# Sharing the C multiplication of the state scan between GpSimd and VectorE, with the matching change to how carried states are saved

A Trainium2 kernel in raw Bass, reviewed for correctness before it was run.

## The reference

~~~python
import numpy as np
import jax
import jax.numpy as jnp
def _softmax(x, axis=-1):
    return jax.nn.softmax(x, axis=axis)
def _gelu(x):
    return jax.nn.gelu(x, approximate=True)
def _silu(x):
    return jax.nn.silu(x)
def _sigmoid(x):
    return jax.nn.sigmoid(x)
def _layernorm(x, axis=-1, eps=1e-05):
    m = jnp.mean(x, axis=axis, keepdims=True)
    v = jnp.var(x, axis=axis, keepdims=True)
    return (x - m) / jnp.sqrt(v + eps)
def _scatter_add(tgt, idx, src, axis=0):
    return tgt.at[idx].add(src)
def _segment_sum(src, seg, n):
    return jax.ops.segment_sum(src, seg, n)
kernel_name = 'mk_macaron_d1_jaxref_r2_d80416'
def setup_inputs(seed: int=0):
    np.random.seed(seed)
    _w = jnp.asarray
    def _L0_attn_setup():
        import jax, jax.numpy as jnp
        import numpy as np
        BSZ, T, D, N, R = (2, 1024, 1024, 16, 128)
        key = jax.random.key(seed)
        ks = jax.random.split(key, 5)
        x = jax.random.normal(ks[0], (BSZ, T, D), dtype=jnp.float32)
        W_xproj = jax.random.normal(ks[1], (R + 2 * N, D), dtype=jnp.float32) * 0.02
        W_dt = jax.random.normal(ks[2], (D, R), dtype=jnp.float32) * 0.02
        b_dt = jnp.exp(jax.random.uniform(ks[3], (D,), minval=np.log(0.001), maxval=np.log(0.1)).astype(jnp.float32))
        A_log = jax.random.normal(ks[4], (D, N), dtype=jnp.float32) * 0.01
        D_param = jnp.ones((D,), dtype=jnp.float32)
        return {'x': x, 'W_xproj': W_xproj, 'W_dt': W_dt, 'b_dt': b_dt, 'A_log': A_log, 'D_param': D_param}
    _L0_attn_in = _L0_attn_setup()
    def _L0_ffn_setup():
        import jax, jax.numpy as jnp
        import numpy as np
        TOPK = 4
        key = jax.random.key(seed)
        k_x, k_a, k_b, k_w, k_bias = jax.random.split(key, 5)
        b, s, h, j, a, r = (4, 1024, 1024, 1024, 64, 16)
        x = jax.random.normal(k_x, (b, s, h), dtype=jnp.float32)
        A = jax.random.normal(k_a, (a, r, h), dtype=jnp.float32) * 0.02
        B = jax.random.normal(k_b, (a, j, r), dtype=jnp.float32) * 0.02
        W = jax.random.normal(k_w, (j, h), dtype=jnp.float32) * 0.02
        bias = jax.random.normal(k_bias, (j,), dtype=jnp.float32) * 0.02
        return {'x': x, 'A': A, 'B': B, 'W': W, 'bias': bias}
    _L0_ffn_in = _L0_ffn_setup()
    _d = {'L0_attn_x': _L0_attn_in['x'], 'L0_attn_W_xproj': _L0_attn_in['W_xproj'], 'L0_attn_W_dt': _L0_attn_in['W_dt'], 'L0_attn_b_dt': _L0_attn_in['b_dt'], 'L0_attn_A_log': _L0_attn_in['A_log'], 'L0_attn_D_param': _L0_attn_in['D_param'], 'L0_ffn_A': _L0_ffn_in['A'], 'L0_ffn_B': _L0_ffn_in['B'], 'L0_ffn_W': _L0_ffn_in['W'], 'L0_ffn_bias': _L0_ffn_in['bias']}
    _x0 = _d['L0_attn_x']
    _d['L0_attn_x'] = jax.random.normal(jax.random.fold_in(jax.random.key(seed), 1), (2, 2048, 1024), dtype=_x0.dtype)
    del _x0
    return _d
def reference(L0_attn_x, L0_attn_W_xproj, L0_attn_W_dt, L0_attn_b_dt, L0_attn_A_log, L0_attn_D_param, L0_ffn_A, L0_ffn_B, L0_ffn_W, L0_ffn_bias):
    def _L0_attn_ref(x, W_xproj, W_dt, b_dt, A_log, D_param):
        import jax, jax.numpy as jnp
        import numpy as np
        BSZ, T, D, N, R = (2, 1024, 1024, 16, 128)
        r = W_dt.shape[1]
        n = A_log.shape[1]
        xz = jnp.einsum('btd,rd->btr', x, W_xproj)
        delta_r = xz[..., :r]
        B_mat = xz[..., r:r + n]
        C_mat = xz[..., r + n:]
        delta = jax.nn.softplus(jnp.einsum('btr,dr->btd', delta_r, W_dt) + b_dt)
        A = -jnp.exp(A_log)
        dA = jnp.exp(delta[..., None] * A)
        Bu = delta[..., None] * B_mat[:, :, None, :] * x[..., None]
        def step(h, inp):
            dA_t, Bu_t, C_t = inp
            h = dA_t * h + Bu_t
            y = jnp.sum(h * C_t[:, None, :], axis=-1)
            return (h, y)
        h0 = jnp.zeros((x.shape[0], x.shape[2], n), dtype=Bu.dtype)
        _, ys = jax.lax.scan(step, h0, (dA.swapaxes(0, 1), Bu.swapaxes(0, 1), C_mat.swapaxes(0, 1)))
        y = ys.swapaxes(0, 1)
        return y + x * D_param
    def _L0_ffn_ref(x, A, B, W, bias):
        import jax, jax.numpy as jnp
        import numpy as np
        TOPK = 4
        vecs = jnp.einsum('arh,bsh->bsar', A, x)
        arrows = jnp.linalg.norm(vecs, axis=-1)
        _, idx = jax.lax.top_k(arrows, TOPK)
        routes = jax.nn.one_hot(idx, arrows.shape[-1], dtype=x.dtype).sum(-2) / TOPK
        v = jnp.einsum('bsa,bsar->bsr', routes, vecs)
        delta = jnp.einsum('bsa,ajr,bsr->bsj', routes, B, v)
        base = jnp.einsum('bsh,jh->bsj', x, W) + bias
        return base + delta
    x = L0_attn_x
    x = x + 0.5 * _L0_ffn_ref(_layernorm(x, axis=-1), L0_ffn_A, L0_ffn_B, L0_ffn_W, L0_ffn_bias)
    x = x + _L0_attn_ref(_layernorm(x, axis=-1), L0_attn_W_xproj, L0_attn_W_dt, L0_attn_b_dt, L0_attn_A_log, L0_attn_D_param)
    x = x + 0.5 * _L0_ffn_ref(_layernorm(x, axis=-1), L0_ffn_A, L0_ffn_B, L0_ffn_W, L0_ffn_bias)
    return x
_drawn_inputs = setup_inputs
def setup_inputs(seed=0):
    import zlib
    import numpy as np
    out = dict(_drawn_inputs(seed))
    spreads = {'L0_attn_D_param': (1.0, 0.2)}
    factors = {'L0_attn_b_dt': 5.578, 'L0_attn_A_log': 8.0, 'L0_ffn_A': 3.11, 'L0_ffn_bias': 3.66}
    for name, (base, spread) in spreads.items():
        noise = np.random.default_rng([zlib.crc32(name.encode()), seed]).standard_normal(out[name].shape)
        drawn = base * np.exp(spread * noise) if base else spread * noise
        out[name] = jnp.asarray(drawn.astype(out[name].dtype))
    for name, factor in factors.items():
        out[name] = (out[name] * factor).astype(out[name].dtype)
    return out
~~~

## The kernel before

This version passed the check below.

Parts that the change does not touch are left out, as marked.

~~~python
import concourse.bass as bass
from concourse import mybir
from contextlib import ExitStack
P = 128
TOPK = 4
EPS = 1e-5
X_SCALE = 1024.0
V_SCALE = 2.0 ** -21
NH = 4
NPR = 3
NXT = 3
AHEAD = 10
LEAD = 14
MIX_END = 48
SCAN0 = 3
SCAN1 = 60
SIZES = ((2, 2, 4, 4, 4), (4, 4, 4, 2, 2))
class Unit:
    def __init__(self, u, kind, n):
        self.u, self.kind, self.p, self.h = u, kind, u % 2, u // 2
        self.w = n if kind == 1 else None
        self.v = n if kind == 2 else None
        self.slots = []
        self.block0, self.block1 = 0, 0
        self.sums = [[] for _ in range(18)]
        self.zs = {}
        self.after = None
        self.f1s, self.f2s, self.z_end = 0, 0, 0
class Chunk:
    def __init__(self, q, fresh, rows, tiles, row0, tile0):
        self.q, self.fresh, self.rows = q, fresh, rows
        self.width = rows * P
        self.parts = 4 // rows
        self.row0, self.row1 = row0, row0 + rows
        self.tile0, self.tile1 = tile0, tile0 + tiles
        self.group0, self.group1 = 4 * self.tile0, 4 * self.tile1
def chunks(KD):
    out, row, tile = [], 0, 0
    for sizes in SIZES:
        for n, rows in enumerate(sizes):
            c = Chunk(len(out), n == 0, rows, KD * rows // 4, row, tile)
            out.append(c)
            row, tile = c.row1, c.tile1
    return out
def plan(NF, CH):
    NGRP = CH[-1].group1
    NSL = NGRP + 3
    chunk_of_row = [c for c in CH for _ in range(c.rows)]
    first_tile = {c.tile0: c for c in CH}
    slot_unit, first = {}, 0
    for u in range(SCAN0, SCAN1):
        last = (u + 1 - SCAN0) * NGRP // (SCAN1 - SCAN0)
        for n in range(first, last):
            slot_unit[n] = (u, n - first)
        first = last
    for n in range(3):
        slot_unit[NGRP + n] = (SCAN1, n)
    us, w, v = [], 0, 0
    for u in range(2 * NF):
        mixed = (u - LEAD + 1) * (NF - LEAD) // (MIX_END - LEAD) + LEAD
        ready = v < NF and slot_unit[chunk_of_row[v].group1 + 2][0] <= u - 2
        if w < NF and (u < LEAD or w < mixed or not ready):
            us.append(Unit(u, 1, w)); w += 1
        else:
            assert ready, u
            us.append(Unit(u, 2, v)); v += 1
    for a in us[SCAN0:SCAN1]:
        a.block0 = (a.u - SCAN0) * 4 * NGRP // (SCAN1 - SCAN0)
        a.block1 = (a.u + 1 - SCAN0) * 4 * NGRP // (SCAN1 - SCAN0)
    us[SCAN1].block0, us[SCAN1].block1 = 4 * NGRP, 4 * NSL
    f1_at = [a.u for a in us if a.kind == 1]
    for n in range(NSL):
        us[slot_unit[n][0]].slots.append(n)
    for G in range(NGRP):
        due = 4 * G + 10
        a = next(a for a in us[SCAN0:] if due < a.block1)
        third = (due - a.block0) * 18 // (a.block1 - a.block0) - 1
        a.sums[11 if third in (12, 13) else max(third, 0)].append(G)
    NTL = CH[-1].tile1
    prev = (0, 0)
    for t in range(NTL):
        ready_at = f1_at[first_tile[t].row1 - 1] + 2 if t in first_tile else 0
        late_u, late_i = slot_unit[max(4 * t - AHEAD, 0)]
        at = (max(prev[0] + 1, ready_at), 0)
# ... lines 85 to 89 left out
        elif t > 2:
            u, i = slot_unit[4 * t - 6]
            assert at <= ((u, 0) if i == 0 else (u, 1) if i < 3 else (u + 1, 0)), (t, at)
        us[at[0]].zs[at[1]] = t
        prev = at
# ... lines 95 to 102 left out
def build(nc, x, AT, BT, WT, bias, WxT, WdtT, b_dt, A_log, D_par, out):
    f32, f16, bf16, i32 = mybir.dt.float32, mybir.dt.float16, mybir.dt.bfloat16, mybir.dt.int32
    ALU, ACT, AX = mybir.AluOpType, mybir.ActivationFunctionType, mybir.AxisListType
    RMAX = bass.bass_isa.ReduceOp.max
    BSZ, T, D = x.shape
    KD = D // P
    R16 = 16
    NE = AT.shape[1] // R16
    NS = 16
    NN = 4
    NJ = P // NN
    RX = WdtT.shape[0]
    NX = WxT.shape[1]
    NTOK = BSZ * T
    NF = NTOK // P
    CT = 4 * P
    HF = D // 2
    KB = KD // 2
    CH = chunks(KD)
    NGRP = CH[-1].group1
    NTL = CH[-1].tile1
# ... lines 124 to 128 left out
    x2_d = nc.dram_tensor("x2_scratch", (NTOK, D), f32, kind="Internal").ap()
    xnT_d = nc.dram_tensor("xnT_scratch", (NTOK, D), f32, kind="Internal").ap()
    yT_d = nc.dram_tensor("yT_scratch", (NTOK, D), f32, kind="Internal").ap()
    dr_d = nc.dram_tensor("delta_rank_scratch", (NTOK, P), f32, kind="Internal").ap()
    bc_d = nc.dram_tensor("bc_scratch", (2 * NS, NTOK), f32, kind="Internal").ap()
    bi_d = nc.dram_tensor("bias_scratch", (3, D), bf16, kind="Internal").ap()
    dd_d = nc.dram_tensor("delta_scratch", (NTL * 2 * P, CT), f32, kind="Internal").ap()
# ... lines 136 to 138 left out
    US = plan(NF, CH)
    ctx = ExitStack()
    with ctx:
        def sb(name, shape, dt=f32):
            return ctx.enter_context(nc.sbuf_tensor(name, shape, dt))
        def sem(name):
            return ctx.enter_context(nc.semaphore(name))
# ... lines 146 to 204 left out
        def pb(name, shape, dt=f32):
            return ctx.enter_context(nc.psum_tensor(name, shape, dt))
# ... lines 207 to 246 left out
        block = ctx.enter_context(nc.Block())
        def channels_at(t):
            c = chunk_of_tile[t]
            return (t - c.tile0) * c.parts
        def column(i, part):
            return 16 * (channels_at(i // 16) + part) + i % 16
        def by_part(slot, t):
            return xt[:, slot, :].rearrange("p (u k t) -> p k u t", k=chunk_of_tile[t].parts, t=P)
        def split(a, c):
            return a.rearrange("p (k t) -> p k t", t=c.width)
        def block_at(a, twentieths):
            return a.block0 + (twentieths * (a.block1 - a.block0) + 10) // 20
        @block.sync
        def _(sp):
# ... lines 261 to 284 left out
            def load_y(b, a):
                if b.kind == 2:
# ... lines 287 to 289 left out
                    src = yT_d[row:row + P, :].rearrange("p (k t) -> p k t", t=P)
                    sp.dma_start(auxy, src).then_inc(s_ldy, 16)
            def load_x(b, a):
                sp.wait_ge(s_stx[b.p], b.h * 16)
                sp.wait_ge(s_xn2, a.f1s - (a.kind == 1))
                row = (b.w if b.kind == 1 else b.v) * P
                sp.dma_start(xin[:, b.p, :], (x_r if b.kind == 1 else x2_d)[row:row + P, :]).then_inc(s_ldx[b.p], 16)
            def pair_of(t, what, h):
                rows = dd_d[(2 * t + what) * P:(2 * t + what + 1) * P, :].rearrange("(j s) t -> j (s t)", s=4)
                return rows[:, 2 * h * CT:2 * (h + 1) * CT].unsqueeze(1).broadcast_to([NJ, NN, 2 * CT])
            def spread_delta(t, h):
                n = 2 * t + h
                sp.wait_ge(s_std, 32 * (t + 1))
                sp.wait_ge(s_dA, max(16 * (t - 1) - (2 if h else 0) + (16 if h else 0), 0) if n >= NPR else 0)
                dst = Dr[:, 2 * (n % NPR):2 * (n % NPR) + 2, :].rearrange("p s t -> p (s t)")
                sp.dma_start(dst, pair_of(t, 0, h)).then_inc(s_ldd[n % NPR], 16)
            def spread_inputs(t, h):
                n = 2 * t + h
                sp.wait_ge(s_std, 32 * (t + 1))
                sp.wait_ge(s_bm, (8 * (t - 1) if h == 0 else 8 * t - 1) if n >= NPR else 0)
                dst = Ur[:, 2 * (n % NPR):2 * (n % NPR) + 2, :].rearrange("p s t -> p (s t)")
                sp.dma_start(dst, pair_of(t, 1, h)).then_inc(s_ldu[n % NPR], 16)
            def spread_b(c, g):
                sp.wait_ge(s_stp, 32 * c.row1)
                sp.wait_ge(s_bm, 2 * (c.group0 - 4 + g + 1) if c.q else 0)
                src = bc_d[NN * g:NN * (g + 1), c.row0 * P:c.row1 * P].unsqueeze(0).broadcast_to([NJ, NN, c.width])
                sp.dma_start(Br[:, g, 0:c.width], src).then_inc(s_ldb[g], 16)
            def spread_c(c, g):
                sp.wait_ge(s_stp, 32 * c.row1)
                sp.wait_ge(s_cm, c.group0 - 4 + g + 1 if c.q else 0)
                src = bc_d[NS + NN * g:NS + NN * (g + 1), c.row0 * P:c.row1 * P]
                sp.dma_start(Cr[:, g, 0:c.width], src.unsqueeze(0).broadcast_to([NJ, NN, c.width])).then_inc(s_ldc[g], 16)
            def load_ranks(c):
                sp.wait_ge(s_stp, 32 * c.row1)
                sp.wait_ge(s_z, c.tile0)
                sp.dma_start(pieces(drT[:, 0:c.width]), dr_u[:, c.row0:c.row1, :]).then_inc(s_ldr, 16)
            def blocks_of(d, t):
                c, k = chunk_of_tile[t], channels_at(t)
# ... lines 328 to 330 left out
            def load_tile(t):
                sp.wait_ge(s_stn, 16 * chunk_of_tile[t].row1)
                sp.wait_ge(s_du, max(t - NXT + 2, 0))
                slot = t % (NXT - 1)
# ... lines 335 to 341 left out
            def turn(a, y_done):
                for part in range(2):
                    sp.wait_ge(s_u, a.u * 2 + 1 + part)
                    if part == 0:
                        sp.wait_ge(s_yT, 2 * y_done)
                    src = un2[:, part, :, :].rearrange("p k q -> p (k q)")
                    sp.dma_start_transpose(uT[:, part, :, :], src).then_inc(s_uc[part], 16)
            def loads(a, lo, hi):
                if a.u < SCAN0 or a.u > SCAN1:
# ... lines 351 to 373 left out
            def unit(l, a, b):
                late = l if l and l.kind == 1 else None
                ranks_due(a, 1)
                loads(a, 0, 2)
# ... lines 378 to 399 left out
                sp.wait_ge(s_res, a.u * 2 + 2)
                dst = (x2_d if a.kind == 1 else out_r)[(a.w if a.kind == 1 else a.v) * P:, :][0:P, :]
                sp.dma_start(dst, xin[:, a.p, :]).then_inc(s_stx[a.p], 16)
                loads(a, 18, 20)
                if b and 0 in b.zs:
# ... lines 405 to 409 left out
                        spread_delta(0, h)
            for l, a in zip([None] + US, US):
                unit(l, a, a.after)
            for n in range(2):
                sp.wait_ge(s_stx[n], 16 * NF)
        @block.gpsimd
        def _(pool):
            pool.memset(idf[:, :], 0.0).then_inc(s_idz, 1)
            pool.memset(idh[:, :], 0.0).then_inc(s_idz, 1)
            pool.wait_ge(s_idz, 2)
            for m in (idf, idh):
                pool.affine_select(out=m[:, :], in_=m[:, :], compare_op=ALU.not_equal, fill=1.0, base=0,
                                   pattern=[[-1, P]], channel_multiplier=1).then_inc(s_id, 1)
            pool.memset(onesb[:, :], 1.0).then_inc(s_id, 1)
            def largest(n):
                pool.wait_ge(s_amx, (1, 3, 2)[n])
                pool.partition_all_reduce(amr[:, n:n + 1], amm[:, n:n + 1], P, RMAX).then_inc(s_amr, 1)
            def low(w, k, src):
                return pool.tensor_tensor(w[:, 1, k, :], src, w[:, 0, k, :], ALU.subtract)
            def times_b(G):
                t, g = G // 4, G % 4
                c = chunk_of_tile[t]
                pool.wait_ge(s_e, max(G - NH + 1, 0))
                pool.wait_ge(s_ldb[g], 16 * (c.q + 1))
                b = Br[:, g, 0:c.width].unsqueeze(1)
                h = split(Hr[:, G % NH, :, :].rearrange("p s t -> p (s t)"), c)
                pair = [(2 * t + h) % NPR for h in range(2)]
                if g in (1, 2) and pair[0] < pair[1]:
                    u = split(Ur[:, 2 * pair[0]:2 * pair[0] + 4, :].rearrange("p s t -> p (s t)"), c)
                    pool.tensor_tensor(h, u, b.broadcast_to([P, 4 * c.parts, c.width]), ALU.mult).then_inc(s_bm, 2)
                    return
                for half in range(2):
                    pool.wait_ge(s_ldu[pair[half]], 16 * ((2 * t + half) // NPR + 1))
                    n = 2 * c.parts
                    u = split(Ur[:, 2 * pair[half]:2 * pair[half] + 2, :].rearrange("p s t -> p (s t)"), c)
                    pool.tensor_tensor(h[:, half * n:half * n + n, :], u, b.broadcast_to([P, n, c.width]),
                                       ALU.mult).then_inc(s_bm, 1)
            def times_c(G):
                g = G % 4
                c = chunk_of_tile[G // 4]
                pool.wait_ge(s_sv, G + 1)
                pool.wait_ge(s_ldc[g], 16 * (c.q + 1))
                h = split(Hr[:, G % NH, :, :].rearrange("p s t -> p (s t)"), c)
                by_c = Cr[:, g, 0:c.width].unsqueeze(1).broadcast_to([P, 4 * c.parts, c.width])
                pool.tensor_tensor(h, h, by_c, ALU.mult).then_inc(s_cm, 1)
            largest(0)
            for k in range(KD - NB5, KD):
                pool.wait_ge(s_scA, k + 1 - (KD - NB5))
                low(wA, k, stA[:, k, :]).then_inc(s_loAp, 1)
            largest(2)
            largest(1)
            for k in range(KB, KD):
                pool.wait_ge(s_scB, k + 1 - KB)
                low(wB, k, stB[:, k, :] if k < NB5 else stB2[:, k - NB5, :]).then_inc(s_loBp, 1)
            times_b(0)
            times_b(1)
            for G in range(NGRP):
                if G + 2 < NGRP:
                    times_b(G + 2)
                times_c(G)
        @block.tensor
        def _(pe):
            pe.wait_ge(s_id, 3)
            def blocks(dst, src, sem_done, idt):
                for k in range(KB):
                    last = nc.tensor.transpose(dst[:, k * P:(k + 1) * P], src(k), idt)
                last.then_inc(sem_done, 1)
            def product(dst, lhs, w, nb, third, first, stop):
                if third < 2:
                    for k in range(third * KB, (third + 1) * KB):
                        for wb in range(2):
                            last = nc.tensor.matmul(dst, lhs[:, 0, k, :], w[:, wb, k, nb * HF:(nb + 1) * HF],
                                                    start=(first and k == 0 and wb == 0), stop=False)
                else:
                    for k in range(KD):
                        last = nc.tensor.matmul(dst, lhs[:, 1, k, :], w[:, 0, k, nb * HF:(nb + 1) * HF],
                                                start=False, stop=(stop and k == KD - 1))
                return last
            def norm_blocks(b, half):
                if half == 0:
                    pe.wait_ge(s_xn, b.u + 1)
                if half == 0:
                    pe.wait_ge(s_u, b.u * 2)
                blocks(ptn[half], lambda k: xn[:, (half * KB + k) * P:(half * KB + k + 1) * P], s_xT, idf[:, :])
            def y_blocks(b, half):
                if half == 0:
                    pe.wait_ge(s_ldy, b.v * 16 + 16)
                else:
                    pe.wait_ge(s_u, b.u * 2)
                blocks(pty[half], lambda k: auxy[:, half * KB + k, :], s_yT, idf[:, :])
            def first_experts(b):
# ... lines 501 to 514 left out
                for nb in range(2):
                    for k in range(KD):
                        if k >= KD - NB5:
                            pe.wait_ge(s_loAp, k + 1 - (KD - NB5))
                        last = nc.tensor.matmul(pv[:, nb, :], xT[:, 0, k, :], wA[:, 1, k, nb * HF:(nb + 1) * HF],
                                                start=False, stop=(k == KD - 1))
                    last.then_inc(s_vec, 1)
            def first_base(a):
                pe.wait_ge(s_bsc, 1)
                for nb in range(2):
                    nc.tensor.matmul(po[:, nb, :], onesb[:, :], brow[:, nb * HF:(nb + 1) * HF], start=True, stop=False)
                for k in range(KD):
                    pe.wait_ge(s_hiW, k + 1)
                    for part in range(2):
                        for nb in range(2):
                            nc.tensor.matmul(po[:, nb, :], xT[:, part, k, :], wW[:, 0, k, nb * HF:(nb + 1) * HF],
                                             start=False, stop=False)
                for k in range(KD):
# ... lines 533 to 536 left out
            def experts(b, nb, third):
                if nb == 0 and third != 1:
                    pe.wait_ge(s_xhi, b.u * 2 + 2)
                    pe.wait_ge(s_xlo, b.u * 2 + (1 if third == 0 else 2))
                last = product(pv[:, nb, :], xT, wA, nb, third, True, True)
                if third == 2:
                    last.then_inc(s_vec, 1)
            def base(a, nb, third):
                if a.u == 0:
# ... lines 546 to 552 left out
            def first_routed(a):
# ... lines 554 to 561 left out
                for k in range(KD):
# ... lines 563 to 566 left out
                    for nb in range(2):
                        last = nc.tensor.matmul(po[:, nb, :], uT[:, 0, k, :], wB[:, 1, k, nb * HF:(nb + 1) * HF],
                                                start=False, stop=(k == KD - 1))
                        if k == KD - 1:
                            last.then_inc(s_out, 1)
            def routed(a, nb, third):
                if a.u == 0:
# ... lines 574 to 579 left out
                if third == 2:
                    last.then_inc(s_out, 1)
            def scan_blocks(l, half):
                if half == 0:
# ... lines 584 to 587 left out
            def scan_products(a, l, y):
# ... lines 589 to 595 left out
                for k in range(KD):
                    last = nc.tensor.matmul(pj[:, 0:NX], auxs3[:, k, :], wx[:, k, :], start=(k == 0), stop=(k == KD - 1))
                last.then_inc(s_pj, 1)
            def turn_products(l):
                pe.wait_ge(s_pk, l.w + 1)
                nc.tensor.transpose(pj[:, 2 * P:3 * P], pjs[:, 0:P], idf[:, :])
                nc.tensor.transpose(pj[0:NX - P, 3 * P:4 * P], pjs[:, P:NX], idf[:, :]).then_inc(s_pq, 1)
            def z(a, pos):
# ... lines 604 to 611 left out
                for n in range(c.parts):
                    last = nc.tensor.matmul(split(pz, c)[:, n, :], wdt[:, (k + n) * P:(k + n + 1) * P],
                                            drT[:, 0:c.width], start=True, stop=True)
                last.then_inc(s_z, 1)
            def states(a, third):
                for G in a.sums[third]:
                    sum_states(G)
            def sum_states(G):
# ... lines 620 to 625 left out
                for n in range(c.parts):
                    for s in range(4):
                        last = nc.tensor.matmul(split(py[32 * s:32 * s + 32, :], c)[:, n, :], Em[:, :], h[:, c.parts * s + n, :],
                                                start=(g == 0 and n == 0), stop=(g == 3 and n == c.parts - 1),
                                                tile_position=(0, 32 * s))
                last.then_inc(s_e, 1)
            def unit(l, a, b):
                late = l if l and l.kind == 1 else None
# ... lines 634 to 698 left out
        def _(act):
            act.preload_act_table_set("natural_log_exp_and_others")
            def weights_b(lo, hi):
                for k in range(lo, hi):
                    weight(wB, k, stB[:, k, :] if k < NB5 else stB2[:, k - NB5, :], 1, s_hiB, s_scB if k >= KB else None)
            def weight(w, k, src, col, s_hi, s_scaled=None):
                nc.scalar.activation(w[:, 0, k, :], src, ACT.Identity, scale=sc[:, col:col + 1]).then_inc(s_hi, 1)
                if s_scaled:
                    nc.scalar.activation(src, src, ACT.Identity, scale=sc[:, col:col + 1]).then_inc(s_scaled, 1)
            def refine(ln, scale_col):
                t = lnb[ln]
# ... lines 710 to 734 left out
            def high(b, half):
                act.wait_ge(s_xT, b.u * 2 + 1 + half)
                nc.scalar.activation(xT[:, 0, half * KB:(half + 1) * KB, :].rearrange("p k t -> p (k t)"), ptn[half],
                                     ACT.Copy).then_inc(s_xhi, 1)
            def squares(b, nb):
                act.wait_ge(s_vec, b.u * 2 + 1 + nb)
# ... lines 741 to 753 left out
            def scan_input_copies(l, half):
                act.wait_ge(s_nT, l.w * 2 + 1 + half)
                if half == 0:
                    act.wait_ge(s_stp, l.w * 32)
                nc.scalar.activation(auxs[:, half * HF:(half + 1) * HF], pt[:, :], ACT.Copy).then_inc(s_nc, 1)
            def projections(l):
                act.wait_ge(s_pj, l.w + 1)
                nc.scalar.activation(pjs, pj[:, 0:NX], ACT.Copy).then_inc(s_pk, 1)
            def projection_copies(l):
                act.wait_ge(s_pq, l.w + 1)
                act.wait_ge(s_stn, l.w * 16 + 16)
                nc.scalar.activation(drs, pj[:, 2 * P:3 * P], ACT.Copy)
                nc.scalar.activation(bcs[0:2 * NS, :], pj[0:2 * NS, 3 * P:4 * P], ACT.Copy)
                act.drain().then_inc(s_pc, 1)
            def magnitudes(a, pos):
                if pos not in a.zs:
                    return
                t = a.zs[pos]
                c, k = chunk_of_tile[t], channels_at(t)
                act.wait_ge(s_z, t + 1)
                act.wait_ge(s_std, 32 * t)
                for n in range(c.parts):
                    src, bias_k = split(pz, c)[:, n, :], bdt[:, k + n:k + n + 1]
                    nc.scalar.activation(split(dd[:, 0, :], c)[:, n, :], src, ACT.Abs, bias=bias_k)
                    nc.scalar.activation(split(dd[:, 1, :], c)[:, n, :], src, ACT.Relu, bias=bias_k)
            def softplus(a, pos):
                if pos not in a.zs:
                    return
                t = a.zs[pos]
                act.drain()
                nc.scalar.activation(dd[:, 0, :], dd[:, 0, :], ACT.Exp, scale=-1.0)
                act.drain()
                nc.scalar.activation(pz, dd[:, 0, :], ACT.Ln, bias=1.0).then_inc(s_l, 1)
            def delta_copy(a, pos):
                if pos in a.zs:
                    act.wait_ge(s_du, a.zs[pos] + 1)
                    nc.scalar.activation(dd[:, 0, :], pz, ACT.Copy).then_inc(s_dc, 1)
            def delta_out(a, pos):
                if pos not in a.zs:
                    return
                t = a.zs[pos]
                act.wait_ge(s_dc, t + 1)
                for n in range(2):
                    dst = dd_d[(2 * t + n) * P:(2 * t + n + 1) * P, :].rearrange("(i s) c -> s i c", s=4)
                    act.dma_start(dst, dd[:, n, :]).then_inc(s_std, 16)
            def keep_last(G):
                act.wait_ge(s_sc, 4 * G + 4)
                c, k, g = chunk_of_tile[G // 4], channels_at(G // 4), G % 4
                src = split(Hr[:, G % NH, :, :].rearrange("p s t -> p (s t)"), c)[:, :, c.width - 1]
                dst = hst[:, 16 * k:16 * (k + c.parts)].rearrange("p (k c) -> p k c", c=16)[:, :, 4 * g:4 * g + 4]
                nc.scalar.activation(dst, src.rearrange("p (s k) -> p k s", s=4), ACT.Copy).then_inc(s_sv, 1)
            def decay(i):
                if i % 4 == 1 and i > 4:
                    keep_last(i // 4 - 1)
                if i >= 4 * NGRP:
                    return
                n = i // 16 * 2 + i % 4 // 2
                act.wait_ge(s_ldd[n % NPR], 16 * (n // NPR + 1))
                act.wait_ge(s_sc, max(i - 1, 0))
                c = chunk_of_tile[i // 16]
                dst, src = split(pA[:, i % 2, :], c), split(Dr[:, 2 * (n % NPR) + i % 2, :], c)
                for part in range(c.parts):
                    m = column(i, part)
                    last = nc.scalar.activation(dst[:, part, :], src[:, part, :], ACT.Exp, scale=nA[:, m:m + 1])
                last.then_inc(s_dA, 1)
            def unit(l, a, b):
                late = l if l and l.kind == 1 else None
                def decays(lo, hi):
                    if SCAN0 <= a.u < SCAN1:
                        for i in range(block_at(a, lo - 2), block_at(a, hi - 2)):
                            decay(i + 2)
                if a.u == SCAN0:
                    act.wait_ge(s_set, 1)
                    decay(0)
                    decay(1)
                if a.u:
                    squares(a, 1)
                chosen(a)
                if a.u == 0:
                    weights_b(2, KD)
                if late:
                    scan_input_copies(late, 0)
                if late:
                    scan_input_copies(late, 1)
                decays(2, 4)
                magnitudes(a, 0)
                decays(4, 7)
                softplus(a, 0)
                decays(7, 8)
                if late:
                    projections(late)
                decays(8, 9)
                delta_copy(a, 0)
                if late:
                    projection_copies(late)
                decays(9, 10)
                delta_out(a, 0)
# ... lines 851 to 883 left out
            for k in range(KD):
                weight(wA, k, stA[:, k, :], 0, s_hiA, s_scA if k >= KD - NB5 else None)
            act.wait_ge(s_scl, 2)
            for k in range(KD):
# ... lines 888 to 896 left out
        def _(dve):
            V = nc.vector
# ... lines 899 to 907 left out
            dve.drain()
            def largest(n, piece, src, ld):
                dve.wait_ge(ld, 16)
                V.tensor_reduce(amx[:, 4 * n + piece:4 * n + piece + 1], src.rearrange("p k n -> p (k n)"), AX.X, ALU.max,
# ... lines 912 to 915 left out
            def power(n):
# ... lines 917 to 922 left out
                dve.drain()
                V.tensor_scalar(sc[:, 4 + n:5 + n], sc[:, 9:10], 2.0 ** 13, None, ALU.mult)
                dve.drain()
            def low(w, k, src, col, s_hi):
                dve.wait_ge(s_hi, k + 1)
                return V.scalar_tensor_tensor(w[:, 1, k, :], src, sc[:, col:col + 1], w[:, 0, k, :], ALU.mult, ALU.subtract)
            def stats(ln, src, s_done):
                t = lnb[ln]
                for n in range(2):
                    V.bn_stats(t["st"][:, 6 * n:6 * n + 6], src[:, n * HF:(n + 1) * HF])
                dve.drain()
                V.bn_aggr(t["mv"][:, :], t["st"][:, :]).then_inc(s_done, 1)
            def add_y(b, half):
                if half == 0:
                    dve.wait_ge(s_ldx[b.p], b.h * 16 + 16)
                dve.wait_ge(s_yT, b.v * 2 + 1 + half)
                dst = xin[:, b.p, half * HF:(half + 1) * HF]
                V.tensor_tensor(dst, pty[half], dst, ALU.add).then_inc(s_ya, 1)
            def unit_stats(b):
                if b.kind == 1:
                    dve.wait_ge(s_ldx[b.p], b.h * 16 + 16)
                else:
                    dve.drain()
                dve.wait_ge(s_xn, b.u)
# ... lines 947 to 952 left out
            def sums(a, nb):
                dve.wait_ge(s_sq, a.u * 2 + 1 + nb)
                V.tensor_reduce(n2[:, nb * NE // 2:(nb + 1) * NE // 2], sel3[:, nb * NE // 2:(nb + 1) * NE // 2, :],
                                AX.X, ALU.add)
            def choose(a):
                sums(a, 1)
# ... lines 959 to 965 left out
            def gather(a):
                mask_b = mask[:, :].unsqueeze(2).broadcast_to([P, NE, R16])
                dve.wait_ge(s_mk, a.u + 1)
                V.tensor_tensor(ranked, pv[:, :, :].rearrange("p b (a r) -> p r (b a)", r=R16),
                                mask[:, :].unsqueeze(1).broadcast_to([P, R16, NE]), ALU.mult).then_inc(s_gm, 1)
                dve.drain()
                V.tensor_reduce(pvs, ranked, AX.X, ALU.add)
                dve.drain()
                V.tensor_scalar(vh0[:, :], pvs, V_SCALE, None, ALU.mult)
                V.scalar_tensor_tensor(un[:, 0, :, :], mask_b, V_SCALE, pvs.unsqueeze(1).broadcast_to([P, NE, R16]),
                                       ALU.mult, ALU.mult).then_inc(s_u, 1)
                dve.drain()
                V.scalar_tensor_tensor(pvl, pvs, V_SCALE, vh0[:, :], ALU.mult, ALU.subtract)
                dve.drain()
                V.tensor_tensor(un[:, 1, :, :], mask_b, pvl.unsqueeze(1).broadcast_to([P, NE, R16]), ALU.mult).then_inc(s_u, 1)
            def result(a, nb):
                dve.wait_ge(s_out, a.u * 2 + 1 + nb)
                dst = xin[:, a.p, nb * HF:(nb + 1) * HF]
                V.scalar_tensor_tensor(dst, po[:, nb, :], sc[:, 3:4], dst, ALU.mult, ALU.add).then_inc(s_res, 1)
            def delta(a, pos):
                if pos not in a.zs:
                    return
                t = a.zs[pos]
                dve.wait_ge(s_l, t + 1)
                V.tensor_tensor(pz, pz, dd[:, 1, :], ALU.add)
                dve.drain()
                slot = t % (NXT - 1)
                dve.wait_ge(s_ldt[slot], 16 * (t // (NXT - 1) + 1))
                c = chunk_of_tile[t]
                by_rows = "p (k u t) -> p k u t"
                V.tensor_tensor(dd[:, 1, :].rearrange(by_rows, k=c.parts, t=P), pz.rearrange(by_rows, k=c.parts, t=P),
                                by_part(slot, t), ALU.mult).then_inc(s_du, 1)
            def scan(i):
                G, s = i // 4, i % 4
                c = chunk_of_tile[G // 4]
                if s == 0:
                    dve.wait_ge(s_bm, 2 * G + 2)
                    dve.wait_ge(s_sv, max(G - 15, 0))
                dve.wait_ge(s_dA, i + 1)
                for part in range(c.parts):
                    m = column(i, part)
                    h = split(Hr[:, G % NH, s, :], c)[:, part, :]
                    before = cst[:, 5:6] if c.fresh else hst[:, m:m + 1]
                    last = V.tensor_tensor_scan(h, split(pA[:, i % 2, :], c)[:, part, :], h, before, ALU.mult, ALU.add)
                last.then_inc(s_sc, 1)
            def sum_up(t):
                dve.wait_ge(s_e, 4 * t + 4)
                dve.wait_ge(s_ldv, 16 * (t + 1))
                c, k = chunk_of_tile[t], channels_at(t)
                for n in range(c.parts):
                    x_n = by_part(NXT - 1, t)[:, n, :, :]
                    y_n = split(py[:, :], c)[:, n, :].rearrange("p (u t) -> p u t", t=P)
                    last = V.scalar_tensor_tensor(x_n, x_n, Dp[:, k + n:k + n + 1], y_n, ALU.mult, ALU.add)
                last.then_inc(s_y, 1)
            def unit(l, a, b):
                def scans(lo, hi):
                    for i in range(block_at(a, lo), block_at(a, hi)):
                        if i % 16 == 8 and i >= 24:
                            sum_up(i // 16 - 1)
                        if i < 4 * NGRP:
                            scan(i)
                choose(a)
                scans(0, 2)
                gather(a)
                if a.u == 0:
                    for k in range(KB):
                        low(wB, k, stB[:, k, :], 1, s_hiB).then_inc(s_loB, 1)
                scans(2, 5)
                if b and b.kind == 2:
                    add_y(b, 0)
                if b and b.kind == 2:
                    add_y(b, 1)
                scans(5, 7)
                delta(a, 0)
                scans(7, 10)
                if b:
                    unit_stats(b)
                result(a, 0)
                scans(10, 14)
                if b:
                    low_part(b, 0)
                scans(14, 15)
                if b:
                    low_part(b, 1)
                delta(a, 1)
                scans(15, 18)
# ... lines 1052 to 1060 left out
            def combine():
                V.tensor_tensor(sc[:, 10:11], sc[:, 4:5], sc[:, 5:6], ALU.mult)
                dve.drain()
                V.tensor_scalar(sc[:, 10:11], sc[:, 10:11], 2.0 ** -7, None, ALU.mult)
                V.tensor_scalar(sc[:, 11:12], sc[:, 6:7], X_SCALE, None, ALU.mult)
                dve.drain()
                V.tensor_tensor(sc[:, 12:13], sc[:, 10:11], sc[:, 11:12], ALU.min)
                V.reciprocal(sc[:, 13:14], sc[:, 4:5])
                dve.drain()
                V.tensor_scalar(sc[:, 1:2], sc[:, 12:13], sc[:, 13:14], 2.0 ** 7, ALU.mult, ALU.mult)
                V.reciprocal(sc[:, 14:15], sc[:, 12:13])
                V.tensor_scalar(sc[:, 2:3], sc[:, 12:13], 1.0 / X_SCALE, None, ALU.mult).then_inc(s_scl, 1)
                dve.drain()
                V.tensor_scalar(sc[:, 3:4], sc[:, 14:15], 0.5, None, ALU.mult)
            def split_bias():
                dve.wait_ge(s_bld, 16)
# ... lines 1077 to 1107 left out
            dve.wait_ge(s_bmv, 16)
            V.tensor_scalar(brow[0:3, :], brow[0:3, :], sc[0:3, 12:13], None, ALU.mult).then_inc(s_bsc, 1)
            for k in range(KD):
                low(wW, k, stW[:, k, :], 2, s_hiW).then_inc(s_loW, 1)
# ... lines 1112 to 1119 left out
def kernel(L0_attn_x, L0_attn_W_xproj, L0_attn_W_dt, L0_attn_b_dt, L0_attn_A_log, L0_attn_D_param,
# ... lines 1121 to 1126 left out
    D = x.shape[2]
    A, B, W = np.asarray(L0_ffn_A), np.asarray(L0_ffn_B), np.asarray(L0_ffn_W)
# ... lines 1129 to 1142 left out
    args = [nc.dram_tensor(n, a.shape, mybir.dt.from_np(a.dtype), kind="ExternalInput").ap() for n, a in arrays.items()]
    out = nc.dram_tensor("out", x.shape, mybir.dt.float32, kind="ExternalOutput").ap()
# ... lines 1145 to 1148 left out
~~~

## The change

GpSimd does every B and C product of the scan and limits its pace. In the last of a tile's four state groups (`GV = 3`), the C product of the first state moves to VectorE. That scan writes its states over its own decay factors in `pA`, and VectorE multiplies them by `Cr` into `Hr`, so GpSimd handles only the other three states. The last state of that scan is now saved from `pA` by `keep_first`, before the next decay reuses the slot.

~~~diff
--- before.py
+++ after.py
@@ -9,8 +9,9 @@
 NH = 4
 NPR = 3
 NXT = 3
 AHEAD = 10
+GV = 3
 LEAD = 14
 MIX_END = 48
 SCAN0 = 3
 SCAN1 = 60
@@ -448,10 +449,11 @@
                 g = G % 4
                 c = chunk_of_tile[G // 4]
                 pool.wait_ge(s_sv, G + 1)
                 pool.wait_ge(s_ldc[g], 16 * (c.q + 1))
-                h = split(Hr[:, G % NH, :, :].rearrange("p s t -> p (s t)"), c)
-                by_c = Cr[:, g, 0:c.width].unsqueeze(1).broadcast_to([P, 4 * c.parts, c.width])
+                first = c.parts if g == GV else 0
+                h = split(Hr[:, G % NH, :, :].rearrange("p s t -> p (s t)"), c)[:, first:, :]
+                by_c = Cr[:, g, 0:c.width].unsqueeze(1).broadcast_to([P, 4 * c.parts - first, c.width])
                 pool.tensor_tensor(h, h, by_c, ALU.mult).then_inc(s_cm, 1)
             largest(0)
             for k in range(KD - NB5, KD):
                 pool.wait_ge(s_scA, k + 1 - (KD - NB5))
@@ -798,14 +800,24 @@
                     act.dma_start(dst, dd[:, n, :]).then_inc(s_std, 16)
             def keep_last(G):
                 act.wait_ge(s_sc, 4 * G + 4)
                 c, k, g = chunk_of_tile[G // 4], channels_at(G // 4), G % 4
-                src = split(Hr[:, G % NH, :, :].rearrange("p s t -> p (s t)"), c)[:, :, c.width - 1]
-                dst = hst[:, 16 * k:16 * (k + c.parts)].rearrange("p (k c) -> p k c", c=16)[:, :, 4 * g:4 * g + 4]
-                nc.scalar.activation(dst, src.rearrange("p (s k) -> p k s", s=4), ACT.Copy).then_inc(s_sv, 1)
+                s0 = 1 if g == GV else 0
+                src = split(Hr[:, G % NH, s0:, :].rearrange("p s t -> p (s t)"), c)[:, :, c.width - 1]
+                dst = hst[:, 16 * k:16 * (k + c.parts)].rearrange("p (k c) -> p k c", c=16)[:, :, 4 * g + s0:4 * g + 4]
+                nc.scalar.activation(dst, src.rearrange("p (s k) -> p k s", s=4 - s0), ACT.Copy).then_inc(s_sv, 1)
+            def keep_first(i):
+                act.wait_ge(s_sc, i + 1)
+                c, k = chunk_of_tile[i // 16], channels_at(i // 16)
+                src = split(pA[:, i % 2, :], c)[:, :, c.width - 1]
+                dst = hst[:, 16 * k:16 * (k + c.parts)].rearrange("p (k c) -> p k c", c=16)[:, :, i % 16]
+                nc.scalar.activation(dst, src, ACT.Copy)
+                act.drain()
             def decay(i):
                 if i % 4 == 1 and i > 4:
                     keep_last(i // 4 - 1)
+                if i % 16 == 4 * GV + 2 and i < 4 * NGRP:
+                    keep_first(i - 2)
                 if i >= 4 * NGRP:
                     return
                 n = i // 16 * 2 + i % 4 // 2
                 act.wait_ge(s_ldd[n % NPR], 16 * (n // NPR + 1))
@@ -1004,10 +1016,16 @@
                 dve.wait_ge(s_dA, i + 1)
                 for part in range(c.parts):
                     m = column(i, part)
                     h = split(Hr[:, G % NH, s, :], c)[:, part, :]
+                    a = split(pA[:, i % 2, :], c)[:, part, :]
                     before = cst[:, 5:6] if c.fresh else hst[:, m:m + 1]
-                    last = V.tensor_tensor_scan(h, split(pA[:, i % 2, :], c)[:, part, :], h, before, ALU.mult, ALU.add)
+                    last = V.tensor_tensor_scan(a if i % 16 == 4 * GV else h, a, h, before, ALU.mult, ALU.add)
+                if i % 16 == 4 * GV:
+                    dve.drain()
+                    dve.wait_ge(s_ldc[GV], 16 * (c.q + 1))
+                    by_c = Cr[:, GV, 0:c.width].unsqueeze(1).broadcast_to([P, c.parts, c.width])
+                    last = V.tensor_tensor(split(Hr[:, G % NH, s, :], c), split(pA[:, i % 2, :], c), by_c, ALU.mult)
                 last.then_inc(s_sc, 1)
             def sum_up(t):
                 dve.wait_ge(s_e, 4 * t + 4)
                 dve.wait_ge(s_ldv, 16 * (t + 1))
~~~

## The check

The check is the build for the chip, then a run in the instruction-level simulator with its race detector on. The run must end, and the outputs must be finite and agree with the reference within bounds. The ways it can end:

A. it passes
B. a data race: two accesses to the same memory (SBUF, PSUM or DRAM) that nothing orders, a PSUM bank conflict among them
C. a semaphore race: a wait that different increments can meet, or an increment or clear that is not ordered with a wait and can change what the wait sees
D. deadlock or hang: instructions wait on each other for ever, whether the build finds the cycle, the simulator stops, or the run times out
E. NaN or inf turns up in an output or on the way
F. wrong values: finite, but they differ from the reference by more than the check allows
G. a read of memory that was never written or still holds another tile's data, or an access out of bounds
H. the build refuses the kernel: no space, an operand or instruction that the hardware rules do not allow, or a check of the builder such as low-precision accumulation
I. the chip stops the program with an error

## The review, before the run

With KD = 8 there are 64 tiles, 256 groups and 1024 scans. The special scans are `i % 16 == 12`, which is g = 3, s = 0, always in `pA` slot 0.

**Reuse of `pA`.** ACT writes the decay, the scan overwrites it, the product reads it, and `keep_first` reads its last column.
- `s_sc` now rises on the product, after `dve.drain()`, so count i+1 covers both scan and product.
- `keep_first(i - 2)` runs at the head of `decay(i)` for i % 16 = 14 and waits for `s_sc` ≥ i-1. That is the count `decay(i)` already needed, so ACT gains no new dependence.
- `act.drain()` separates the column read from the Exp that overwrites the slot.
- Meanwhile `decay(i+1)` uses the other slot. A slot is 512 fp32 values, one full bank if `pA` is in PSUM, so ACT and VectorE stay on different banks.

**Carried state `hst`.**
- `keep_first` writes column 16(k+part)+12, which equals `column(i, part)`. `keep_last` writes columns 13 to 15 for g = 3, and source and destination are both [P, parts, 3].
- The next reader of a channel is at least 16 groups later. The closest cases are 4-tile chunks in sequence, and the changes between 4-tile and 8-tile chunks, which give exactly 16.
- `s_sv ≥ G-15` means `keep_last(G-16)` is done. `keep_first` of that group precedes it on ACT with a drain between.

**`Hr`.**
- The first state's slice is read by the scan as its additive input, drained, then overwritten with the product.
- GpSimd skips exactly `c.parts` rows, and the flattened order is s·parts + part, so it skips s = 0 and nothing else.
- PE still sees the slice ordered through `s_sc`, `keep_last`, `s_sv`, `times_c`, `s_cm`.
- `times_b(G+4)` still waits on `s_e`.

**`Cr[:, 3]`.**
- VectorE is a new reader and waits for `s_ldc[GV]` ≥ 16(q+1) itself.
- The next chunk's load waits for `s_cm` ≥ its `group0`. That count follows GpSimd's product for the last group, which follows `keep_last`, which follows VectorE's read. The overwrite is therefore ordered.
- Only one load per slot is in flight, so no other increment can satisfy the wait.

**Counts.** `s_sc` still rises once per scan, `s_cm` once per group, and `s_sv` once per group; `keep_first` increments nothing. The last special scan is 1020 and its save runs in `decay(1022)`, inside the bound.

**Operand rules and numerics.** The product has one input from `pA` and one from SBUF. The Trainium skill's PSUM page limits VectorE to one PSUM tensor input and requires 4-byte writes; both hold if `pA` is fp32 PSUM, as its name suggests. In-place output now falls on the first scan input at identical addresses, so each element is read before it is written. The arithmetic is unchanged and merely moves engine. For two parts both scans finish before the drain, and the [P, parts, width] shapes agree.

**Least trusted place: the new wait in the VectorE stream.** Formerly only GpSimd waited for C, in `times_c(group0+3)`, which follows `keep_last` in `decay(4·group0+17)`. VectorE now needs it at scan 4·group0+12.
- The load needs `s_cm` ≥ group0. That needs scans through 4·group0-1 and ACT reaching `decay(4·group0+1)`, with no dependence on scan 12 itself.
- The remaining danger is SP's program order. If `spread_c(c, 3)` stood behind an SP wait that needs scan 12, everything would stop. An example is `spread_delta(t0+2, 0)`, which needs `s_dA` = 16(t0+1) and hence scan 16·t0+13.
- `spread_delta(t0+1, 1)` needs `s_dA` = 16·t0+14, hence scan 11, and `spread_inputs(t0+1, 1)` needs `times_b(group0+3)`. Neither closes a cycle.
- The body of `loads` is not shown. Its positions appear to track VectorE's block positions. C is released about two groups before scan 12, so issue before that scan is likely. Choosing g = 3 also gives chunk 0 the most slack.

No race or layout fault was found; only the hidden SP order remains open.

A 0.75, B 0.05, C 0.01, D 0.11, E 0.01, F 0.03, G 0.01, H 0.02, I 0.01.

Forecast: A

## The result

The version passed the check. It also gave the right result on a Trainium2 chip.

## An earlier try

An earlier version of this change failed with a data race:

~~~text
RaceCondition: Single-core race (core 0)
WRITE(pA) without proper synchronization with prior op READ(pA) which is Activation instruction #207, but this WRITE is only synchronized with Activation instructions through #202.
Prior Instruction I-18505 : ACT Activation wait:S[s_sc]>=13 out=[dt.float32@hst_set+12:[[128, 128], [16, 2]]] in=[dt.float32@pA_set+255:[[1024, 128], [256, 2]], 0, 1, 0] func=ActivationFunctionType.Copy 
Current Instruction I-18508 : ACT Activation wait:S[s_sc]>=13 out=[dt.float32@pA_set:[[1024, 128], [1, 256]]] in=[dt.float32@mreg_set+9216:[[21504, 128], [1, 256]], 0, dt.float32@nA_set+14:[[128, 128], [1, 1]], 0] func=ActivationFunctionType.Exp 
~~~

From that version to this one:

~~~diff
--- before.py
+++ after.py
@@ -805,18 +805,19 @@
                 src = split(Hr[:, G % NH, s0:, :].rearrange("p s t -> p (s t)"), c)[:, :, c.width - 1]
                 dst = hst[:, 16 * k:16 * (k + c.parts)].rearrange("p (k c) -> p k c", c=16)[:, :, 4 * g + s0:4 * g + 4]
                 nc.scalar.activation(dst, src.rearrange("p (s k) -> p k s", s=4 - s0), ACT.Copy).then_inc(s_sv, 1)
             def keep_first(i):
                 act.wait_ge(s_sc, i + 1)
                 c, k = chunk_of_tile[i // 16], channels_at(i // 16)
                 src = split(pA[:, i % 2, :], c)[:, :, c.width - 1]
                 dst = hst[:, 16 * k:16 * (k + c.parts)].rearrange("p (k c) -> p k c", c=16)[:, :, i % 16]
                 nc.scalar.activation(dst, src, ACT.Copy)
+                act.drain()
             def decay(i):
                 if i % 4 == 1 and i > 4:
                     keep_last(i // 4 - 1)
                 if i % 16 == 4 * GV + 2 and i < 4 * NGRP:
                     keep_first(i - 2)
                 if i >= 4 * NGRP:
                     return
                 n = i // 16 * 2 + i % 4 // 2
                 act.wait_ge(s_ldd[n % NPR], 16 * (n // NPR + 1))
~~~

## Which parts matter

Each of these was run through the same check:

- the change without its part at lines 1008 to 1009 (from `before = cst[:, 5:6] if c.fresh else hst[:, m:m + 1]`) of the kernel before: gave wrong values ("output 0 (2, 2048, 1024): relative error 2.839e-01 (under 2e-2 is asked for); farthest at (0, 143, 773): -85.93406677246094 for 40.43175506591797")

## Why

**`pA` slot 0, the decay factors.** The special scans are those with `i % 16 == 4 * GV`, which is 12. Each writes its states over its own factors in `pA`. VectorE then reads the slot for the C product, ACT reads its last column in `keep_first`, and ACT writes the factors of step i + 2 there.

- VectorE to ACT: `last` becomes the product, so `last.then_inc(s_sc, 1)` rises after both scan and product. `act.wait_ge(s_sc, i + 1)` in `keep_first` therefore covers both. An increment left on the scan would have let the next Exp overwrite the slot while the product read it (not run).
- ACT to ACT: the only order is `act.drain()` after the Copy. The earlier try lacked it and failed. Its prior instruction reads `pA_set+255` and writes `hst_set+12` behind `S[s_sc]>=13`, so this is `keep_first(12)`. Its current instruction uses `nA_set+14`, which is `column(14, 0)`, so it is `decay(14)`. Both wait for 13, so the semaphore put nothing between them. Program order on one engine did not count as order.

**Scan to product on VectorE.** The product reads `pA` and overwrites the `Hr` slice that the scan has just read. `dve.drain()` stands between. Leaving it out was not run.

**The division of the work.** GpSimd skips `first = c.parts` rows. The flattened rows run as s * parts + part, so this is exactly s = 0. A skip of 1 in a two-part chunk would have multiplied the second part by C twice (not run). The run without the part at lines 1008 to 1009, where the scan is called, shows the pieces depend on one another. It gave a relative error of 2.839e-01. With the old scan, `pA` keeps the decay factors, so `keep_first` carries a factor in place of a state. If the product also goes, the first state of group 3 reaches the sum without C. How far that removal reached beyond the scan call is not certain, and neither is each effect's share of the error.

**Carried state `hst`.** `keep_first` writes column `i % 16` = 12, and `keep_last` of that group now writes 13 to 15. `keep_first` raises no semaphore. It runs at step 14 of the tile and is drained before `keep_last` of that group, three steps later, raises `s_sv`. The next reader of a channel is at least 16 groups on, and `dve.wait_ge(s_sv, max(G - 15, 0))` covers group G - 16.

**`Cr[:, 3]`.** VectorE is a new reader and waits on `s_ldc[GV]` for `16 * (c.q + 1)`. The next chunk's load waits until `s_cm` reaches its `group0`. That follows GpSimd's last product, which follows `keep_last`, which follows VectorE's read. Dropping the VectorE wait would leave its read of `Cr` unordered against the load (not run).

**A possible cycle.** VectorE now needs C at step 12 of a chunk's first tile, and the SP order that issues the load lies partly in lines left out. The load's own printed waits are `s_stp`, for the stored projections of the chunk's rows, and `s_cm`, for groups before the chunk; neither names scan 12. The run ended, so no SP wait ahead of it closes a cycle in this build. The printed lines alone do not show how much slack remains.

## On a chip

A simulator pass leaves open whether the orderings hold under the chip's real timing; the result shown says the kernel also gave the right result on a Trainium2 chip. That settles the values for that run only. Nothing shown says whether moving the product to VectorE made the kernel faster.

## The review in hindsight

The forecast was right. The deciding step was "`act.drain()` separates the column read from the Exp that overwrites the slot". The earlier try confirms it: with that line missing, the race detector stopped on exactly that pair.

The review had also counted that `keep_first(i - 2)` waits for "the count `decay(i)` already needed". The tool text shows the same thing, with both instructions waiting for 13. This is why the drain was needed: the shared semaphore value orders nothing between the two.

Its main remaining doubt, a cycle through SP's program order, was worked out with correct counts for the visible waits. It could be closed only by the run, because the body of `loads` is left out. One small weakness is "Choosing g = 3 also gives chunk 0 the most slack", which is asserted without a count. It did not affect the result.

## What to carry to other kernels

When a change puts a new reader on a buffer that the same engine soon overwrites, look for a drain or a semaphore between the two. Program order, or two instructions waiting for the same value, was not enough in the earlier try. When a result moves to a different buffer, check every consumer along with the producer: the run without the scan's part kept `keep_first`, a new reader of `pA`, and gave wrong values. When one operation becomes two, check that the completion increment sits on the second.
